# Layer norm, decayed attention scan, second norm and gated feed-forward with residuals

A Trainium2 kernel in raw Bass, and a series of changes to it. Each change is traced through the code, then its result is given.

The kernel works through 16 sequences of 128 tokens and 256 channels as eight units of two sequences, with two units to a feed-forward group. For each unit the scalar engine forms exponentials of the normalised input, the tensor engine transposes them into PSUM, and the vector engine runs the decayed scans; the pool engine weighs the values of the first units, divides numerator by denominator into `yk` and adds it to `xc`. The result x1 is transposed into a PSUM bank, normalised again, split into the high and low parts `xh` and `xl`, and multiplied by the gate and up weights through the three-slot ring `ps_f`; the gated product is multiplied by the down weights into the accumulator `ps_d`. Each engine runs a fixed list of calls, and explicit semaphores with counted waits order the hand-overs between engines and the reuse of buffers. A check of the low weight bits, published in `flag`, chooses between float32r and float32 matmuls.

## The inputs

The reference program's inputs, by name, type and shape:

~~~text
x: float32 [16, 128, 256]
ctx_2048: float32 [16, 128, 256]
L0_xattn_time_decay: float32 [256]
L0_xattn_time_first: float32 [256]
L0_ffn_gate_w: float32 [704, 256]
L0_ffn_up_w: float32 [704, 256]
L0_ffn_down_w: float32 [256, 704]
L0_ffn_gate_s: float32 [704]
L0_ffn_up_s: float32 [704]
L0_ffn_down_s: float32 [256]
~~~

## The kernel

This version passes the check below.

~~~python
from contextlib import ExitStack
import concourse.bass as bass
from concourse import mybir
ALU = mybir.AluOpType
ACT = mybir.ActivationFunctionType
F32 = mybir.dt.float32
F32R = mybir.dt.float32r
I32 = mybir.dt.int32
U16 = mybir.dt.uint16
BF16 = mybir.dt.bfloat16
P = 128
B, T, C = 16, 128, 256
INTER = 704
CC = C // P
UB = 2
UT = UB * T
UNITS = B // UB
GU = 2
GT = GU * UT
GROUPS = UNITS // GU
SEG = CC * UB
W = SEG * T
FULL = INTER // P
REST = INTER - FULL * P
MC = FULL + 1
GUC = 2 * FULL + 1
SLOTS = 2 * FULL + 1
RING = 3
HALVED = 3
PIECE = 3
HIGH_POOL = ()
FIN_ACT = ()
RSTD_POOL = ()
TAIL = 3 * MC + 2
EPS = 1e-5
SHIFT = 27.0
F_MAX = 55.0
LIFT_TOP = 2 * SHIFT
TOK_UNITS = 4
V_TD, V_TF, V_GS, V_US, V_DS = 0, CC, 2 * CC, 2 * CC + MC, 2 * CC + 2 * MC
V_V0 = V_DS + CC
V_N = V_V0 + CC * B
HS = 4
LN_EXP, SILU = "natural_log_exp_and_others", "silu_and_others"
WGU_N, WD_N = CC * GUC * P, MC * C
assert 2 * REST == P and GT == 512 and W == 512
def build(nc, x_tok, x_ch, v_tok, v_ch, w_gu, w_d, vecs, out_ch):
    with ExitStack() as ctx:
        def sb(name, shape, dt=F32):
            return ctx.enter_context(nc.sbuf_tensor(name, shape, dt))
        def psum(name, shape):
            return ctx.enter_context(nc.psum_tensor(name, shape, F32))
        def sem(name):
            return ctx.enter_context(nc.semaphore(name))
        xt = sb("xt", [P, B, C])
        xc = sb("xc", [P, CC, B * T])
        vt = sb("vt", [P, TOK_UNITS * UB, C])
        vc = sb("vc", [P, CC, (UNITS - TOK_UNITS) * UT])
        wgu = sb("wgu", [P, CC, GUC, P])
        wgu_r = sb("wgu_r", [P, CC, GUC, P], F32R)
        wd = sb("wd", [P, MC, C])
        wd_r = sb("wd_r", [P, MC, C], F32R)
        vec = sb("vec", [P, V_N])
        ident = sb("ident", [P, P])
        ones = sb("ones", [P, 1])
        epsc = sb("epsc", [P, 1])
        mhalf = sb("mhalf", [P, GU * UB])
        decay = sb("decay", [P, SEG, T])
        edc = sb("edc", [P, CC])
        dcol = sb("dcol", [P, CC])
        tfc = sb("tfc", [P, CC])
        fcol = sb("fcol", [P, CC])
        lift = sb("lift", [P, 1])
        elift = sb("elift", [P, 1])
        junk = sb("junk", [P, WD_N], BF16)
        wsum = sb("wsum", [P, CC + 1])
        flag = sb("flag", [1, 1], I32)
        st1 = sb("st1", [P, B, 6])
        mv1 = sb("mv1", [P, B, 2])
        lv1 = sb("lv1", [P, B])
        rs1 = sb("rs1", [P, B])
        mr1 = sb("mr1", [P, B])
        nb1 = sb("nb1", [P, B])
        ek = sb("ek", [P, B, C])
        sbe = sb("sbe", [P, 2, SEG, T])
        sbp = sb("sbp", [P, 2, SEG, T])
        den = sb("den", [P, 2, SEG, T])
        num = sb("num", [P, 2, SEG, T])
        rden = sb("rden", [P, 2, SEG, T])
        yk = sb("yk", [P, 2, SEG, T])
        st2 = sb("st2", [P, B, 6])
        mv2 = sb("mv2", [P, B, 2])
        ve2 = sb("ve2", [P, B])
        rs2 = sb("rs2", [P, B])
        mr2 = sb("mr2", [P, B])
        nb2 = sb("nb2", [P, B])
        nt = sb("nt", [P, 2, UB, C])
        xh = sb("xh", [P, 2, CC, GT], F32R)
        xl = sb("xl", [P, 2, CC, GT], F32R)
        sil = sb("sil", [P, 2, GT])
        h = sb("h", [P, HS, GT])
        hh = sb("hh", [P, FULL, GT], F32R)
        hl = sb("hl", [P, FULL, GT], F32R)
        hx = sb("hx", [P, GT], F32R)
        dsc = sb("dsc", [P, 2, CC, GT])
        ps_a = psum("ps_a", [P, SEG, T])
        ps_b = psum("ps_b", [P, SEG, T])
        ps_x = psum("ps_x", [P, W])
        ps_f = psum("ps_f", [P, RING, GT])
        ps_d = psum("ps_d", [P, CC, GT])
        s_vec = sem("s_vec")
        s_xt = [sem(f"s_xt{u}") for u in range(UNITS)]
        s_vt = [sem(f"s_vt{k}") for k in range(GU + GROUPS - 1)]
        s_xc = [sem(f"s_xc{g}") for g in range(GROUPS)]
        s_wgu, s_wd, s_wgur, s_wdr, s_out = (sem(n) for n in ("s_wgu", "s_wd", "s_wgur", "s_wdr", "s_out"))
        s_const, s_ident, s_ones, s_zero = (sem(n) for n in ("s_const", "s_ident", "s_ones", "s_zero"))
        s_edc, s_dcol, s_tfc, s_f, s_decay, s_lift = (sem(n) for n in (
            "s_edc", "s_dcol", "s_tfc", "s_f", "s_decay", "s_lift"))
        s_wsum, s_wcnt, s_flag = (sem(n) for n in ("s_wsum", "s_wcnt", "s_flag"))
        s_st1, s_mv1, s_lv1, s_rs1, s_ve1, s_rs1p, s_mr1, s_nb1, s_ek = (sem(n) for n in (
            "s_st1", "s_mv1", "s_lv1", "s_rs1", "s_ve1", "s_rs1p", "s_mr1", "s_nb1", "s_ek"))
        s_pk, s_eT, s_pT, s_mp, s_se, s_sp = (sem(n) for n in ("s_pk", "s_eT", "s_pT", "s_mp", "s_se", "s_sp"))
        s_den, s_num, s_ln, s_rd, s_y, s_v0, s_x1 = (sem(n) for n in (
            "s_den", "s_num", "s_ln", "s_rd", "s_y", "s_v0", "s_x1"))
        s_x1T, s_st2, s_mv2, s_ve2, s_rs2a, s_rs2, s_mr2, s_nb2, s_nt, s_nT, s_xh, s_xl = (sem(n) for n in (
            "s_x1T", "s_st2", "s_mv2", "s_ve2", "s_rs2a", "s_rs2", "s_mr2", "s_nb2", "s_nt", "s_nT", "s_xh", "s_xl"))
        s_gate, s_up, s_sil, s_h, s_hh, s_hhp, s_hl, s_hx, s_dn, s_fin, s_set, s_res = (sem(n) for n in (
            "s_gate", "s_up", "s_sil", "s_h", "s_hh", "s_hhp", "s_hl", "s_hx", "s_dn", "s_fin", "s_set", "s_res"))
        s_tail = [sem(f"s_tail{c}") for c in range(CC)]
        def seqs(u):
            return slice(u * UB, (u + 1) * UB)
        def pair(u):
            return (seqs(u), u + 1) if u < GU else (slice((u - 1) * UB, (u + 1) * UB), u // GU + GU)
        def v_load(u):
            return u if u < GU else u // GU + GU - 1
        def unit_cols(u):
            return slice(u * UT, (u + 1) * UT)
        def later(t, u):
            return t[:, :, unit_cols(u)].rearrange("p c (b t) -> p c b t", t=T)[:, :, :, 1:T]
        def x1_bank(u):
            return ps_d[:, 0, :] if u == 1 else ps_x[:, :]
        def slot(n, part):
            g, m = divmod(n, MC)
            return g * SLOTS + 2 * m + (part if m < FULL else 0)
        def wait_slot_free(eng, i):
            if i < RING:
                return
            g, k = divmod(i - RING, SLOTS)
            n = g * MC + k // 2
            if k == 2 * FULL:
                eng.wait_ge(s_hx, g + 1)
            elif k % 2 == 0:
                eng.wait_ge(s_sil, n + 1)
            else:
                eng.wait_ge(s_h, n + 1)
        def wait_high(eng, n):
            k = sum(i <= n for i in HIGH_POOL)
            if n in HIGH_POOL:
                eng.wait_ge(s_hhp, k)
            else:
                eng.wait_ge(s_hh, n + 1 - k)
        def wait_finished(eng, g):
            if g in FIN_ACT:
                eng.wait_ge(s_set, CC * (FIN_ACT.index(g) + 1))
            else:
                eng.wait_ge(s_fin, CC * (g + 1 - len([i for i in FIN_ACT if i < g])))
        def wait_low(eng, n):
            g, m = divmod(n, MC)
            if m < FULL:
                eng.wait_ge(s_hl, FULL * g + m + 1)
            else:
                eng.wait_ge(s_hx, g + 1)
        block = ctx.enter_context(nc.Block())
        @block.sync
        def _(sp):
            def load_x(u):
                sp.dma_start(xt[:, seqs(u), :], x_tok[seqs(u), :, :].rearrange("b t c -> t b c")).then_inc(s_xt[u], 16)
            def load_v(k):
                g = k - GU + 1
                if k < GU or g < TOK_UNITS // GU:
                    bs = seqs(k) if k < GU else slice(g * GU * UB, (g + 1) * GU * UB)
                    sp.dma_start(vt[:, bs, :], v_tok[bs, :, :].rearrange("b t c -> t b c")).then_inc(s_vt[k], 16)
                else:
                    o = (g - TOK_UNITS // GU) * GT
                    sp.dma_start(vc[:, :, o:o + GT], v_ch[:, o:o + GT].rearrange("(k p) n -> p k n", p=P)).then_inc(s_vt[k], 16)
            def load_res(g):
                ts = slice(g * GT, (g + 1) * GT)
                sp.dma_start(xc[:, :, ts], x_ch[:, ts].rearrange("(k p) n -> p k n", p=P)).then_inc(s_xc[g], 16)
            load_x(0); load_x(1); load_x(2); load_x(3); load_v(0); load_v(1)
            sp.dma_start(wgu[:, :, :, :].rearrange("p c m n -> p (c m n)"), w_gu).then_inc(s_wgu, 16)
            sp.dma_start(wd[:, :, :].rearrange("p m n -> p (m n)"), w_d).then_inc(s_wd, 16)
            load_res(0); load_v(2); load_x(4); load_x(5); load_v(3); load_res(1)
            load_x(6); load_x(7); load_v(4); load_res(2); load_res(3)
            for g in range(GROUPS):
                for c in range(CC):
                    if g in FIN_ACT:
                        sp.wait_ge(s_res, FIN_ACT.index(g) + 1)
                    else:
                        sp.wait_ge(s_fin, CC * (g - len([i for i in FIN_ACT if i < g])) + c + 1)
                    sp.dma_start(out_ch[c * P:(c + 1) * P, g * GT:(g + 1) * GT],
                                 xc[:, c, g * GT:(g + 1) * GT]).then_inc(s_out, 16)
            sp.wait_ge(s_out, 16 * GROUPS * CC)
        @block.gpsimd
        def _(pool):
            nc.gpsimd.memset(epsc[:, :], EPS).then_inc(s_const, 1)
            nc.gpsimd.memset(mhalf[:, :], -0.5).then_inc(s_const, 1)
            nc.gpsimd.memset(ident[:, :], 0.0).then_inc(s_const, 1)
            pool.wait_ge(s_const, 3)
            nc.gpsimd.affine_select(out=ident[:, :], in_=ident[:, :], compare_op=ALU.not_equal, fill=1.0,
                                    base=0, pattern=[[-1, P]], channel_multiplier=1).then_inc(s_ident, 1)
            def bias1(u):
                q, k = pair(u)
                if u in RSTD_POOL:
                    i = RSTD_POOL.index(u) + 1
                    pool.wait_ge(s_mv1, u + 1)
                    nc.gpsimd.tensor_scalar(lv1[:, q], mv1[:, q, 1], 1.0, EPS, ALU.mult, ALU.add).then_inc(s_ve1, 1)
                    pool.wait_ge(s_ve1, i)
                    nc.gpsimd.tensor_tensor(rs1[:, q], lv1[:, q], mhalf[:, :], ALU.pow).then_inc(s_rs1p, 1)
                    pool.wait_ge(s_rs1p, i)
                else:
                    pool.wait_ge(s_rs1, k - sum(i < u for i in RSTD_POOL))
                nc.gpsimd.tensor_tensor(mr1[:, q], mv1[:, q, 0], rs1[:, q], ALU.mult).then_inc(s_mr1, 1)
                pool.wait_ge(s_mr1, k)
                nc.gpsimd.tensor_scalar(nb1[:, q], mr1[:, q], -1.0, -SHIFT, ALU.mult, ALU.add).then_inc(s_nb1, 1)
            def weigh(u):
                pool.wait_ge(s_ek, u + 1)
                pool.wait_ge(s_vt[v_load(u)], 16)
                nc.gpsimd.tensor_tensor(vt[:, seqs(u), :], vt[:, seqs(u), :], ek[:, seqs(u), :], ALU.mult).then_inc(s_pk, 1)
            def first(g):
                pool.wait_ge(s_vec, 16)
                pool.wait_ge(s_xc[g], 16)
                nb = GU * UB
                x0 = xc[:, :, g * GT:(g + 1) * GT].rearrange("p c (b t) -> p c b t", t=T)[:, :, :, 0]
                v0 = vec[:, V_V0:V_N].rearrange("p (c b) -> p c b", c=CC)[:, :, g * nb:(g + 1) * nb]
                nc.gpsimd.tensor_tensor(x0, x0, v0, ALU.add).then_inc(s_v0, 1)
            def divide(u):
                pool.wait_ge(s_num, u + 1)
                pool.wait_ge(s_rd, u + 1)
                if u >= 2:
                    pool.wait_ge(s_x1, u - 1)
                nc.gpsimd.tensor_tensor(yk[:, u % 2, :, 1:T], num[:, u % 2, :, 1:T], rden[:, u % 2, :, 1:T],
                                        ALU.mult).then_inc(s_y, 1)
            def add_y(u):
                pool.wait_ge(s_y, u + 1)
                pool.wait_ge(s_v0, u // GU + 1)
                nc.gpsimd.tensor_tensor(later(xc, u), later(xc, u),
                                        yk[:, u % 2, :, 1:T].rearrange("p (c b) t -> p c b t", c=CC),
                                        ALU.add).then_inc(s_x1, 1)
            def rstd2(u):
                if u < GU:
                    pool.wait_ge(s_rs2a, u + 1)
                else:
                    pool.wait_ge(s_mv2, u + 1)
                    nc.gpsimd.tensor_scalar(ve2[:, seqs(u)], mv2[:, seqs(u), 1], 1.0, EPS, ALU.mult, ALU.add).then_inc(s_ve2, 1)
                    pool.wait_ge(s_ve2, u + 1)
                    nc.gpsimd.tensor_tensor(rs2[:, seqs(u)], ve2[:, seqs(u)], mhalf[:, 0:UB], ALU.pow).then_inc(s_rs2, 1)
                    pool.wait_ge(s_rs2, u - GU + 1)
                nc.gpsimd.tensor_tensor(mr2[:, seqs(u)], mv2[:, seqs(u), 0], rs2[:, seqs(u)], ALU.mult).then_inc(s_mr2, 1)
                pool.wait_ge(s_mr2, u + 1)
                nc.gpsimd.tensor_scalar(nb2[:, seqs(u)], mr2[:, seqs(u)], -1.0, 0.0, ALU.mult, ALU.add).then_inc(s_nb2, 1)
            def whi(i):
                if i < 4:
                    pool.wait_ge(s_wgu, 16)
                    q = slice(PIECE * i, min(PIECE * (i + 1), GUC))
                    nc.gpsimd.tensor_copy(wgu_r[:, :, q, :].rearrange("p c m n -> p c (m n)"),
                                          wgu[:, :, q, :].rearrange("p c m n -> p c (m n)")).then_inc(s_wgur, 1)
                else:
                    pool.wait_ge(s_wd, 16)
                    q = slice((i - 4) * (MC // 2), (i - 3) * (MC // 2))
                    nc.gpsimd.tensor_copy(wd_r[:, q, :], wd[:, q, :]).then_inc(s_wdr, 1)
            def low_h(n):
                g, m = divmod(n, MC)
                wait_high(pool, n)
                if g >= 1:
                    pool.wait_ge(s_dn, CC * (n - MC + 1))
                nc.gpsimd.tensor_tensor(hl[:, m, :], h[:, n % HS, :], hh[:, m, :].bitcast(F32),
                                        ALU.subtract).then_inc(s_hl, 1)
            def high_h(n):
                g, m = divmod(n, MC)
                pool.wait_ge(s_h, n + 1)
                if g >= 1:
                    pool.wait_ge(s_dn, CC * (n - MC + 1))
                nc.gpsimd.tensor_copy(hh[:, m, :], h[:, n % HS, :]).then_inc(s_hhp, 1)
            def add_res(g):
                pool.wait_ge(s_x1, GU * (g + 1))
                pool.wait_ge(s_set, CC * (FIN_ACT.index(g) + 1))
                ts = slice(g * GT, (g + 1) * GT)
                nc.gpsimd.tensor_tensor(xc[:, :, ts], xc[:, :, ts], dsc[:, FIN_ACT.index(g) % 2, :, :], ALU.add).then_inc(s_res, 1)
            bias1(0); weigh(0); bias1(1); bias1(3); weigh(1); divide(0); first(0); add_y(0); divide(1); add_y(1)
            whi(0); weigh(2); rstd2(0); bias1(5); rstd2(1); whi(4); weigh(3); first(1); divide(2); add_y(2); whi(1)
            whi(2); divide(3); rstd2(2); whi(3); low_h(0); add_y(3); low_h(1); low_h(2); first(2); whi(5); low_h(3)
            rstd2(3); bias1(7); low_h(4); divide(4); add_y(4); rstd2(4); divide(5); add_y(5); low_h(6); low_h(7)
            rstd2(5); low_h(8); first(3); divide(6); add_y(6); low_h(9); low_h(10); rstd2(6); divide(7); add_y(7)
            low_h(12); low_h(13); rstd2(7); low_h(14); low_h(15); low_h(16); low_h(18); low_h(19); low_h(20)
            low_h(21); low_h(22)
        @block.scalar
        def _(act):
            def tables(name):
                nc.scalar.preload_act_table_set(name)
            act.dma_start(vec[:, :], vecs).then_inc(s_vec, 16)
            tables(LN_EXP)
            act.wait_ge(s_vec, 16)
            nc.scalar.activation(edc[:, :], vec[:, V_TD:V_TD + CC], ACT.Exp).then_inc(s_edc, 1)
            act.wait_ge(s_edc, 1)
            nc.scalar.activation(dcol[:, :], edc[:, :], ACT.Exp, scale=-1.0).then_inc(s_dcol, 1)
            act.wait_ge(s_tfc, 1)
            nc.scalar.activation(fcol[:, :], tfc[:, :], ACT.Exp).then_inc(s_f, 1)
            def elift_():
                act.wait_ge(s_lift, 3)
                nc.scalar.activation(elift[:, :], lift[:, :], ACT.Exp).then_inc(s_f, 1)
            def rstd1(u):
                act.wait_ge(s_mv1, u + 1)
                if u == 0:
                    act.wait_ge(s_const, 3)
                q, k = pair(u)
                nc.scalar.activation(lv1[:, q], mv1[:, q, 1], ACT.Ln, bias=epsc[:, 0:1]).then_inc(s_lv1, 1)
                act.wait_ge(s_lv1, k - sum(i < u for i in RSTD_POOL))
                nc.scalar.activation(rs1[:, q], lv1[:, q], ACT.Exp, scale=-0.5).then_inc(s_rs1, 1)
            def expk(u):
                act.wait_ge(s_xt[u], 16)
                act.wait_ge(s_nb1, u + 1 if u < GU else u // GU + GU)
                for b in range(u * UB, (u + 1) * UB):
                    last = nc.scalar.activation(ek[:, b, :], xt[:, b, :], ACT.Exp, scale=rs1[:, b:b + 1], bias=nb1[:, b:b + 1])
                last.then_inc(s_ek, 1)
            def log_den(u):
                act.wait_ge(s_den, u + 1)
                if u == 0:
                    act.wait_ge(s_f, 2)
                if u >= 2:
                    act.wait_ge(s_y, u - 1)
                nc.scalar.activation(rden[:, u % 2, :, 1:T], den[:, u % 2, :, 1:T], ACT.Ln, scale=elift[:, 0:1]).then_inc(s_ln, 1)
            def recip(u):
                act.wait_ge(s_ln, u + 1)
                d = rden[:, u % 2, :, 1:T]
                nc.scalar.activation(d, d, ACT.Exp, scale=-1.0, bias=lift[:, 0:1]).then_inc(s_rd, 1)
            def rstd2a(u):
                act.wait_ge(s_mv2, u + 1)
                nc.scalar.activation(ve2[:, seqs(u)], mv2[:, seqs(u), 1], ACT.Ln, bias=epsc[:, 0:1]).then_inc(s_ve2, 1)
                act.wait_ge(s_ve2, u + 1)
                nc.scalar.activation(rs2[:, seqs(u)], ve2[:, seqs(u)], ACT.Exp, scale=-0.5).then_inc(s_rs2a, 1)
            def norm2(u):
                act.wait_ge(s_nb2, u + 1)
                if u >= 2:
                    act.wait_ge(s_nT, u - 1)
                for b in range(UB):
                    q = u * UB + b
                    last = nc.scalar.activation(nt[:, u % 2, b, :], x1_bank(u)[:, b * C:(b + 1) * C], ACT.Identity,
                                                scale=rs2[:, q:q + 1], bias=nb2[:, q:q + 1])
                last.then_inc(s_nt, 1)
            def high_n(u):
                g = u // GU
                act.wait_ge(s_nT, u + 1)
                if g >= 2:
                    act.wait_ge(s_gate, MC * (g - 1))
                    act.wait_ge(s_up, FULL * (g - 1))
                o = (u % GU) * UT
                nc.scalar.activation(xh[:, g % 2, :, o:o + UT], x1_bank(u).rearrange("p (c n) -> p c n", c=CC),
                                     ACT.Copy).then_inc(s_xh, 1)
            def wcheck(k):
                act.wait_ge(s_wgu if k < CC else s_wd, 16)
                raw = wgu[:, k, :, :].rearrange("p m n -> p (m n)") if k < CC else wd[:, :, :].rearrange("p m n -> p (m n)")
                n = GUC * P if k < CC else WD_N
                low = raw.bitcast(U16).rearrange("p (n two) -> p n two", two=2)[:, :, 0]
                if k:
                    act.wait_ge(s_wsum, k)
                nc.scalar.activation(junk[:, 0:n], low, ACT.Copy, accum_out=wsum[:, k:k + 1]).then_inc(s_wsum, 1)
            def silu(n):
                g, m = divmod(n, MC)
                act.wait_ge(s_gate, n + 1)
                if n >= 2:
                    act.wait_ge(s_h, n - 1)
                f = ps_f[:, slot(n, 0) % RING, :]
                if m < FULL:
                    nc.scalar.activation(sil[:, n % 2, :], f, ACT.Silu, scale=vec[:, V_GS + m:V_GS + m + 1]).then_inc(s_sil, 1)
                else:
                    nc.scalar.activation(sil[REST:P, n % 2, :], f[0:REST, :], ACT.Silu,
                                         scale=vec[0:REST, V_GS + m:V_GS + m + 1]).then_inc(s_sil, 1)
            def high_h(n):
                g, m = divmod(n, MC)
                act.wait_ge(s_h, n + 1)
                if g >= 1:
                    act.wait_ge(s_dn, CC * (n - MC + 1))
                if m < FULL:
                    nc.scalar.activation(hh[:, m, :], h[:, n % HS, :], ACT.Copy).then_inc(s_hh, 1)
                else:
                    nc.scalar.activation(hx[REST:P, :], ps_f[REST:P, slot(n, 1) % RING, :], ACT.Copy).then_inc(s_hh, 1)
            def settle(g):
                k = FIN_ACT.index(g)
                if k >= 2:
                    act.wait_ge(s_res, k - 1)
                for c in range(CC):
                    act.wait_ge(s_dn, CC * (MC * (g + 1) - 1) + c + 1)
                    nc.scalar.activation(dsc[:, k % 2, c, :], ps_d[:, c, :], ACT.Copy, scale=vec[:, V_DS + c:V_DS + c + 1]).then_inc(s_set, 1)
            rstd1(0); expk(0); elift_(); rstd1(1); expk(1); rstd1(3); log_den(0); expk(2); recip(0); wcheck(0)
            log_den(1); recip(1); wcheck(1); wcheck(2); log_den(2); recip(2); expk(3); rstd2a(0); rstd1(5); rstd2a(1)
            norm2(0); norm2(1); expk(4); high_n(0); log_den(3); high_n(1); expk(5); recip(3); tables(SILU); silu(0)
            silu(1); high_h(0); norm2(2); silu(2); high_h(1); silu(3); high_h(2); high_n(2); silu(4); high_h(3)
            silu(5); tables(LN_EXP); log_den(4); rstd1(7); high_h(4); recip(4); norm2(3); expk(6); high_n(3); expk(7)
            log_den(5); high_h(5); recip(5); tables(SILU); silu(6); silu(7); norm2(4); high_h(6); silu(8); high_n(4)
            high_h(7); silu(9); tables(LN_EXP); log_den(6); recip(6); high_h(8); norm2(5); tables(SILU); silu(10)
            high_n(5); high_h(9); silu(11); high_h(10); silu(12); high_h(11); tables(LN_EXP); log_den(7); recip(7)
            tables(SILU); silu(13); norm2(6); silu(14); high_n(6); high_h(12); silu(15); high_h(13); high_h(14)
            high_h(15); silu(16); norm2(7); silu(17); high_n(7); high_h(16); high_h(17); silu(18); silu(19)
            high_h(18); silu(20); high_h(19); silu(21); high_h(20); high_h(21); silu(22); silu(23); high_h(22)
            high_h(23)
        @block.vector
        def _(dve):
            nc.vector.memset(decay[:, :, :], 0.0).then_inc(s_zero, 1)
            nc.vector.memset(ones[:, :], 1.0).then_inc(s_ones, 1)
            dve.wait_ge(s_vec, 16)
            nc.vector.tensor_scalar(tfc[:, :], vec[:, V_TF:V_TF + CC], F_MAX, None, ALU.min).then_inc(s_tfc, 1)
            dve.wait_ge(s_tfc, 1)
            def lift_():
                nc.vector.tensor_scalar(lift[:, :], tfc[:, 0:1], tfc[:, 1:2], None, ALU.max).then_inc(s_lift, 1)
                dve.wait_ge(s_lift, 1)
                nc.vector.tensor_scalar(lift[:, :], lift[:, :], -1.0, LIFT_TOP, ALU.mult, ALU.add).then_inc(s_lift, 1)
                dve.wait_ge(s_lift, 2)
                nc.vector.tensor_scalar(lift[:, :], lift[:, :], SHIFT, None, ALU.min).then_inc(s_lift, 1)
            def decay_():
                dve.wait_ge(s_zero, 1)
                dve.wait_ge(s_dcol, 1)
                for c in range(CC):
                    cols = decay[:, c * UB:(c + 1) * UB, 1:T]
                    last = nc.vector.tensor_scalar(cols, cols, dcol[:, c:c + 1], None, ALU.add)
                last.then_inc(s_decay, 1)
            def publish():
                dve.wait_ge(s_wcnt, 1)
                nc.vector.tensor_scalar(flag[:, :], ps_d[0:1, 1, 0:1], 0.0, None, ALU.is_gt).then_inc(s_flag, 1)
            def stats1(u):
                dve.wait_ge(s_xt[u], 16)
                for b in range(u * UB, (u + 1) * UB):
                    last = nc.vector.bn_stats(st1[:, b, :], xt[:, b, :])
                last.then_inc(s_st1, 1)
            def aggr1(u):
                dve.wait_ge(s_st1, u + 1)
                for b in range(u * UB, (u + 1) * UB):
                    last = nc.vector.bn_aggr(mv1[:, b, :], st1[:, b, :])
                last.then_inc(s_mv1, 1)
            def mulp(u):
                dve.wait_ge(s_eT, u + 1)
                dve.wait_ge(s_vt[v_load(u)], 16)
                dve.wait_ge(s_num, u)
                o = (u - TOK_UNITS) * UT
                nc.vector.tensor_tensor(ps_b[:, :, :].rearrange("p (c b) t -> p c (b t)", c=CC),
                                        ps_a[:, :, :].rearrange("p (c b) t -> p c (b t)", c=CC), vc[:, :, o:o + UT],
                                        ALU.mult).then_inc(s_mp, 1)
            def scan_e(u):
                if u == 0:
                    dve.wait_ge(s_decay, 1)
                if u >= 2:
                    dve.wait_ge(s_den, u - 1)
                dve.wait_ge(s_eT, u + 1)
                nc.vector.tensor_tensor_scan(sbe[:, u % 2, :, :].rearrange("p q t -> p (q t)"),
                                             decay[:, :, :].rearrange("p q t -> p (q t)"),
                                             ps_a[:, :, :].rearrange("p q t -> p (q t)"), 0.0, ALU.mult, ALU.add).then_inc(s_se, 1)
            def scan_p(u):
                if u >= 2:
                    dve.wait_ge(s_num, u - 1)
                if u < TOK_UNITS:
                    dve.wait_ge(s_pT, u + 1)
                else:
                    dve.wait_ge(s_mp, u - TOK_UNITS + 1)
                nc.vector.tensor_tensor_scan(sbp[:, u % 2, :, :].rearrange("p q t -> p (q t)"),
                                             decay[:, :, :].rearrange("p q t -> p (q t)"),
                                             ps_b[:, :, :].rearrange("p q t -> p (q t)"), 0.0, ALU.mult, ALU.add).then_inc(s_sp, 1)
            def denom(u):
                if u == 0:
                    dve.wait_ge(s_f, 1)
                if u >= 2:
                    dve.wait_ge(s_ln, u - 1)
                if u >= TOK_UNITS:
                    dve.wait_ge(s_mp, u - TOK_UNITS + 1)
                dve.wait_ge(s_se, u + 1)
                for c in range(CC):
                    q = slice(c * UB, (c + 1) * UB)
                    last = nc.vector.scalar_tensor_tensor(den[:, u % 2, q, 1:T], ps_a[:, q, 1:T], fcol[:, c:c + 1],
                                                          sbe[:, u % 2, q, 0:T - 1], ALU.mult, ALU.add)
                last.then_inc(s_den, 1)
            def numer(u):
                if u >= 2:
                    dve.wait_ge(s_y, u - 1)
                dve.wait_ge(s_sp, u + 1)
                for c in range(CC):
                    q = slice(c * UB, (c + 1) * UB)
                    last = nc.vector.scalar_tensor_tensor(num[:, u % 2, q, 1:T], ps_b[:, q, 1:T], fcol[:, c:c + 1],
                                                          sbp[:, u % 2, q, 0:T - 1], ALU.mult, ALU.add)
                last.then_inc(s_num, 1)
            def stats2(u):
                dve.wait_ge(s_x1T, u + 1)
                for b in range(UB):
                    last = nc.vector.bn_stats(st2[:, u * UB + b, :], x1_bank(u)[:, b * C:(b + 1) * C])
                last.then_inc(s_st2, 1)
            def aggr2(u):
                dve.wait_ge(s_st2, u + 1)
                for b in range(u * UB, (u + 1) * UB):
                    last = nc.vector.bn_aggr(mv2[:, b, :], st2[:, b, :])
                last.then_inc(s_mv2, 1)
            def low_n(u):
                g = u // GU
                dve.wait_ge(s_xh, u + 1)
                if g >= 2:
                    dve.wait_ge(s_gate, MC * (g - 1))
                    dve.wait_ge(s_up, FULL * (g - 1))
                o = (u % GU) * UT
                nc.vector.tensor_tensor(xl[:, g % 2, :, o:o + UT], x1_bank(u).rearrange("p (c n) -> p c n", c=CC),
                                        xh[:, g % 2, :, o:o + UT].bitcast(F32), ALU.subtract).then_inc(s_xl, 1)
            def gated(n):
                g, m = divmod(n, MC)
                dve.wait_ge(s_sil, n + 1)
                if m < FULL:
                    dve.wait_ge(s_up, FULL * g + m + 1)
                else:
                    dve.wait_ge(s_gate, n + 1)
                if m < FULL and n >= HS and (n - HS) % MC < FULL:
                    wait_high(dve, n - HS)
                    wait_low(dve, n - HS)
                r = slice(0, P) if m < FULL else slice(REST, P)
                up = ps_f[r, slot(n, 1) % RING, :]
                nc.vector.scalar_tensor_tensor(h[:, n % HS, :] if m < FULL else up, up, vec[r, V_US + m:V_US + m + 1],
                                               sil[r, n % 2, :], ALU.mult, ALU.mult).then_inc(s_h, 1)
            def low_rest(n):
                wait_high(dve, n)
                if n >= MC:
                    dve.wait_ge(s_dn, CC * (n - MC + 1))
                nc.vector.tensor_tensor(hx[0:REST, :], ps_f[REST:P, slot(n, 1) % RING, :], hx[REST:P, :].bitcast(F32),
                                        ALU.subtract).then_inc(s_hx, 1)
            def residual(g, c):
                ts = slice(g * GT, (g + 1) * GT)
                nc.vector.scalar_tensor_tensor(xc[:, c, ts], ps_d[:, c, :], vec[:, V_DS + c:V_DS + c + 1],
                                               xc[:, c, ts], ALU.mult, ALU.add).then_inc(s_fin, 1)
            def finish(g):
                dve.wait_ge(s_x1, GU * (g + 1))
                for c in range(CC):
                    dve.wait_ge(s_dn, CC * (MC * (g + 1) - 1) + c + 1)
                    residual(g, c)
            def finish_c(c):
                dve.wait_ge(s_x1, UNITS)
                dve.wait_ge(s_tail[c], 1)
                residual(GROUPS - 1, c)
            lift_(); stats1(0); aggr1(0); stats1(1); stats1(2); decay_(); aggr1(1); aggr1(2); stats1(3); scan_e(0)
            aggr1(3); denom(0); scan_p(0); scan_e(1); numer(0); denom(1); scan_p(1); scan_e(2); numer(1); denom(2)
            stats1(4); stats1(5); stats2(0); aggr1(4); aggr1(5); aggr2(0); stats2(1); publish(); aggr2(1); scan_e(3)
            scan_p(2); denom(3); numer(2); stats1(6); low_n(0); scan_p(3); low_n(1); numer(3); stats2(2); mulp(4)
            aggr2(2); gated(0); gated(1); scan_p(4); scan_e(4); gated(2); stats1(7); gated(3); low_n(2); numer(4)
            denom(4); aggr1(6); stats2(3); aggr1(7); aggr2(3); gated(4); gated(5); mulp(5); scan_e(5); scan_p(5)
            denom(5); low_n(3); numer(5); stats2(4); low_rest(5); aggr2(4); scan_e(6); gated(6); mulp(6); gated(7)
            finish(0); low_n(4); denom(6); stats2(5); aggr2(5); gated(8); gated(9); scan_p(6); numer(6); scan_e(7)
            low_n(5); gated(10); gated(11); mulp(7); stats2(6); denom(7); low_rest(11); gated(12); aggr2(6); scan_p(7)
            numer(7); gated(13); finish(1); low_n(6); gated(14); stats2(7); aggr2(7); gated(15); gated(16); gated(17)
            low_n(7); low_rest(17); gated(18); gated(19); finish(2); gated(20); gated(21); gated(22); gated(23)
            low_rest(23); finish_c(0); finish_c(1)
        @block.tensor
        def _(pe):
            def e_T(u):
                pe.wait_ge(s_ek, u + 1)
                if u >= 1:
                    pe.wait_ge(s_den, u)
                for c in range(CC):
                    for b in range(UB):
                        last = nc.tensor.transpose(ps_a[:, c * UB + b, :], ek[:, u * UB + b, c * P:(c + 1) * P], ident[:, :])
                last.then_inc(s_eT, 1)
            def p_T(u):
                pe.wait_ge(s_pk, u + 1)
                if u >= 1:
                    pe.wait_ge(s_num, u)
                for c in range(CC):
                    for b in range(UB):
                        last = nc.tensor.transpose(ps_b[:, c * UB + b, :], vt[:, u * UB + b, c * P:(c + 1) * P], ident[:, :])
                last.then_inc(s_pT, 1)
            def x1_T(u):
                pe.wait_ge(s_x1, u + 1)
                if u >= 2:
                    pe.wait_ge(s_xl, u if u > 2 else 1)
                for b in range(UB):
                    for c in range(CC):
                        t0 = u * UT + b * T
                        last = nc.tensor.transpose(x1_bank(u)[:, b * C + c * P:b * C + (c + 1) * P], xc[:, c, t0:t0 + T],
                                                   ident[:, :])
                last.then_inc(s_x1T, 1)
            def n_T(u):
                pe.wait_ge(s_nt, u + 1)
                for b in range(UB):
                    for c in range(CC):
                        last = nc.tensor.transpose(x1_bank(u)[:, c * UT + b * T:c * UT + (b + 1) * T],
                                                   nt[:, u % 2, b, c * P:(c + 1) * P], ident[:, :])
                last.then_inc(s_nT, 1)
            def product(n, part, exact, half=None):
                g, m = divmod(n, MC)
                i = slot(n, part)
                if half == 0:
                    pe.wait_ge(s_xl, 1)
                elif m == 0 and part == 0:
                    pe.wait_ge(s_xl, GU * (g + 1))
                tile = 2 * m + part
                if g == 0:
                    pe.wait_ge(s_wgur, tile // PIECE + 1)
                wait_slot_free(pe, i)
                ts = slice(0, GT) if half is None else slice(half * UT, (half + 1) * UT)
                for c in range(CC):
                    for x in (xh, xl):
                        w, a = (wgu_r[:, c, tile, :], x[:, g % 2, c, ts]) if exact else (
                            wgu[:, c, tile, :], x[:, g % 2, c, ts].bitcast(F32))
                        last = nc.tensor.matmul(ps_f[:, i % RING, ts], w, a, start=c == 0 and x is xh,
                                                stop=c == CC - 1 and x is xl)
                if half != 0:
                    last.then_inc((s_gate, s_up)[part], 1)
            def down_(n, exact, chunks):
                g, m = divmod(n, MC)
                if g == 0:
                    pe.wait_ge(s_wdr, m // (MC // 2) + 1)
                if m == 0 and g >= 1:
                    wait_finished(pe, g - 1)
                wait_low(pe, n)
                acts = (hh[:, m, :], hl[:, m, :]) if m < FULL else (hx[:, :],)
                for c in chunks:
                    for i, a in enumerate(acts):
                        cs = slice(c * P, (c + 1) * P)
                        last = nc.tensor.matmul(ps_d[:, c, :], wd_r[:, m, cs] if exact else wd[:, m, cs],
                                                a if exact else a.bitcast(F32),
                                                start=m == 0 and i == 0, stop=m == MC - 1 and i == len(acts) - 1)
                    if n < TAIL:
                        last.then_inc(s_dn, 1)
                    elif n == GROUPS * MC - 1:
                        last.then_inc(s_tail[c], 1)
            def warm(k):
                for _ in range(k):
                    nc.tensor.matmul(ps_f[:, RING - 1, 0:P], ident[:, :], ident[:, :], start=True, stop=True)
            def count():
                pe.wait_ge(s_ones, 1)
                pe.wait_ge(s_wsum, CC + 1)
                for k in range(CC + 1):
                    last = nc.tensor.matmul(ps_d[0:1, 1, 0:1], ones[:, :], wsum[:, k:k + 1], start=k == 0, stop=k == CC)
                last.then_inc(s_wcnt, 1)
            def rest_of_program(exact):
                def gate(n):
                    product(n, 0, exact, 1 if slot(n, 0) < HALVED else None)
                def up(n):
                    product(n, 1, exact, 1 if slot(n, 1) < HALVED else None)
                def gatea(n):
                    product(n, 0, exact, 0)
                def upa(n):
                    product(n, 1, exact, 0)
                def down(n):
                    down_(n, exact, range(CC) if n < TAIL else (0,))
                def downb(n):
                    down_(n, exact, (1,))
                warm(2); n_T(0); warm(1); n_T(1); e_T(4); p_T(3); gatea(0); upa(0); gatea(1); x1_T(2); gate(0); gate(1); up(0); up(1)
                gate(2); gate(3); up(2); up(3); n_T(2); gate(4); gate(5); x1_T(3); down(0); up(4); e_T(5); down(1)
                down(2); down(3); n_T(3); down(4); e_T(6); x1_T(4); gate(6); up(6); gate(7); down(5); up(7); gate(8)
                n_T(4); gate(9); up(8); x1_T(5); down(6); up(9); e_T(7); gate(10); gate(11); down(7); n_T(5); up(10)
                down(8); gate(12); x1_T(6); up(12); down(9); up(13); down(10); gate(13); gate(14); down(11); up(14)
                n_T(6); gate(15); up(15); x1_T(7); up(16); gate(16); down(12); gate(17); down(13); n_T(7); down(14)
                down(15); gate(18); down(16); gate(19); up(18); up(19); down(17); gate(20); gate(21); up(20); up(21)
                down(18); gate(22); up(22); gate(23); down(19); down(20); downb(20); down(21); downb(21); down(22)
                downb(22); down(23); downb(23)
            pe.wait_ge(s_ident, 1)
            warm(12); e_T(0); warm(5); p_T(0); warm(5); e_T(1); warm(8); p_T(1); e_T(2); warm(8); x1_T(0); warm(8)
            warm(4); x1_T(1); count(); e_T(3); warm(2); p_T(2)
            pe.wait_ge(s_wgu, 16)
            pe.wait_ge(s_wd, 16)
            pe.wait_ge(s_flag, 1)
            found = pe.value_load(flag[0:1, 0:1], min_val=0, max_val=1)
            with pe.If(found < 1):
                rest_of_program(True)
            with pe.Else():
                rest_of_program(False)
            pe.nop()
def kernel(x, ctx_2048, L0_xattn_time_decay, L0_xattn_time_first, L0_ffn_gate_w, L0_ffn_up_w, L0_ffn_down_w,
           L0_ffn_gate_s, L0_ffn_up_s, L0_ffn_down_s):
    import numpy as np
    import concourse.bacc as bacc
    from concourse.bass_utils import run_bass_kernel_spmd
    x, v = np.asarray(x), np.asarray(ctx_2048)
    cut = FULL * P
    def tiles(w, n):
        return w.reshape(n, P, -1).transpose(1, 0, 2)
    gT, uT = np.asarray(L0_ffn_gate_w).T, np.asarray(L0_ffn_up_w).T
    full = np.stack([gT[:, :cut].reshape(C, FULL, P), uT[:, :cut].reshape(C, FULL, P)], axis=2).reshape(C, 2 * cut)
    gu = np.concatenate([full, gT[:, cut:], uT[:, cut:]], axis=1)
    dT = np.asarray(L0_ffn_down_w).T
    dT = np.concatenate([dT[:cut], dT[cut:], dT[cut:]], axis=0)
    gs, us = np.asarray(L0_ffn_gate_s), np.asarray(L0_ffn_up_s)
    cols = [np.asarray(L0_xattn_time_decay), np.asarray(L0_xattn_time_first), np.concatenate([gs, gs[cut:]]),
            np.concatenate([us, us[cut:]]), np.asarray(L0_ffn_down_s)]
    vecs = np.concatenate([a.reshape(-1, P) for a in cols], axis=0).T
    v0 = v[:, 0, :].T.reshape(CC, P, B).transpose(1, 0, 2).reshape(P, CC * B)
    nt = TOK_UNITS * UB
    arrays = {
        "x_tok": x,
        "x_ch": x.reshape(B * T, C).T,
        "v_tok": v[:nt],
        "v_ch": v[nt:].reshape((B - nt) * T, C).T,
        "w_gu": tiles(gu, CC).reshape(P, WGU_N),
        "w_d": tiles(dT, MC).reshape(P, WD_N),
        "vecs": np.concatenate([vecs, v0], axis=1),
    }
    arrays = {k: np.ascontiguousarray(a) for k, a in arrays.items()}
    nc = bacc.Bacc("TRN2", target_bir_lowering=False, num_devices=1)
    args = [nc.dram_tensor(k, a.shape, F32, kind="ExternalInput").ap() for k, a in arrays.items()]
    out = nc.dram_tensor("out_ch", (C, B * T), F32, kind="ExternalOutput").ap()
    build(nc, *args, out)
    r = run_bass_kernel_spmd(nc, [arrays], core_ids=[0])
    return np.ascontiguousarray(r.results[0]["out_ch"].T).reshape(B, T, C)
~~~

## The check

Each version is built for the chip and then run in the instruction-level simulator with its race detector on. The run must end, and the outputs must be finite and agree with the reference within bounds. A version can fail by a data race (a PSUM bank conflict among them), a semaphore race, a deadlock, NaN or inf, wrong values, a read of memory that it has not written, or a refusal by the build. The simulator fills memory that was never written with NaN and refuses most reads of bytes that still belong to an earlier tile.

## Change 1, to the kernel above

This one passes the check and is taken as given; a later change starts from it.

~~~diff
--- before.py
+++ after.py
@@ -120,8 +120,8 @@
         s_st1, s_mv1, s_lv1, s_rs1, s_ve1, s_rs1p, s_mr1, s_nb1, s_ek = (sem(n) for n in (
             "s_st1", "s_mv1", "s_lv1", "s_rs1", "s_ve1", "s_rs1p", "s_mr1", "s_nb1", "s_ek"))
         s_pk, s_eT, s_pT, s_mp, s_se, s_sp = (sem(n) for n in ("s_pk", "s_eT", "s_pT", "s_mp", "s_se", "s_sp"))
-        s_den, s_num, s_ln, s_rd, s_y, s_v0, s_x1 = (sem(n) for n in (
-            "s_den", "s_num", "s_ln", "s_rd", "s_y", "s_v0", "s_x1"))
+        s_den, s_num, s_ln, s_rd, s_y, s_yv, s_v0, s_x1 = (sem(n) for n in (
+            "s_den", "s_num", "s_ln", "s_rd", "s_y", "s_yv", "s_v0", "s_x1"))
         s_x1T, s_st2, s_mv2, s_ve2, s_rs2a, s_rs2, s_mr2, s_nb2, s_nt, s_nT, s_xh, s_xl = (sem(n) for n in (
             "s_x1T", "s_st2", "s_mv2", "s_ve2", "s_rs2a", "s_rs2", "s_mr2", "s_nb2", "s_nt", "s_nT", "s_xh", "s_xl"))
         s_gate, s_up, s_sil, s_h, s_hh, s_hhp, s_hl, s_hx, s_dn, s_fin, s_set, s_res = (sem(n) for n in (
@@ -186,10 +186,11 @@
             def load_res(g):
                 ts = slice(g * GT, (g + 1) * GT)
                 sp.dma_start(xc[:, :, ts], x_ch[:, ts].rearrange("(k p) n -> p k n", p=P)).then_inc(s_xc[g], 16)
-            load_x(0); load_x(1); load_x(2); load_x(3); load_v(0); load_v(1)
-            sp.dma_start(wgu[:, :, :, :].rearrange("p c m n -> p (c m n)"), w_gu).then_inc(s_wgu, 16)
-            sp.dma_start(wd[:, :, :].rearrange("p m n -> p (m n)"), w_d).then_inc(s_wd, 16)
-            load_res(0); load_v(2); load_x(4); load_x(5); load_v(3); load_res(1)
+            def load_wgu():
+                sp.dma_start(wgu[:, :, :, :].rearrange("p c m n -> p (c m n)"), w_gu).then_inc(s_wgu, 16)
+            def load_wd():
+                sp.dma_start(wd[:, :, :].rearrange("p m n -> p (m n)"), w_d).then_inc(s_wd, 16)
+            load_x(0); load_x(1); load_x(2); load_x(3); load_v(0); load_v(1); load_wgu(); load_wd(); load_res(0); load_v(2); load_x(4); load_x(5); load_v(3); load_res(1)
             load_x(6); load_x(7); load_v(4); load_res(2); load_res(3)
             for g in range(GROUPS):
                 for c in range(CC):
~~~

## Change 2, on top of change 1

~~~diff
--- before.py
+++ after.py
@@ -26,6 +26,8 @@
 GUC = 2 * FULL + 1
 SLOTS = 2 * FULL + 1
 RING = 3
+YB = 3
+X1_PE = 2
 HALVED = 3
 PIECE = 3
 HIGH_POOL = ()
@@ -87,7 +89,7 @@
         den = sb("den", [P, 2, SEG, T])
         num = sb("num", [P, 2, SEG, T])
         rden = sb("rden", [P, 2, SEG, T])
-        yk = sb("yk", [P, 2, SEG, T])
+        yk = sb("yk", [P, YB, SEG, T])
         st2 = sb("st2", [P, B, 6])
         mv2 = sb("mv2", [P, B, 2])
         ve2 = sb("ve2", [P, B])
@@ -227,6 +229,10 @@
                 pool.wait_ge(s_ek, u + 1)
                 pool.wait_ge(s_vt[v_load(u)], 16)
                 nc.gpsimd.tensor_tensor(vt[:, seqs(u), :], vt[:, seqs(u), :], ek[:, seqs(u), :], ALU.mult).then_inc(s_pk, 1)
+            def lead(u):
+                pool.wait_ge(s_vec, 16)
+                v0 = vec[:, V_V0:V_N].rearrange("p (c b) -> p c b", c=CC)[:, :, seqs(u)]
+                nc.gpsimd.tensor_copy(yk[:, u % YB, :, 0].rearrange("p (c b) -> p c b", c=CC), v0).then_inc(s_yv, 1)
             def first(g):
                 pool.wait_ge(s_vec, 16)
                 pool.wait_ge(s_xc[g], 16)
@@ -237,16 +243,25 @@
             def divide(u):
                 pool.wait_ge(s_num, u + 1)
                 pool.wait_ge(s_rd, u + 1)
-                if u >= 2:
-                    pool.wait_ge(s_x1, u - 1)
-                nc.gpsimd.tensor_tensor(yk[:, u % 2, :, 1:T], num[:, u % 2, :, 1:T], rden[:, u % 2, :, 1:T],
+                if u >= YB:
+                    pool.wait_ge(s_x1, u - YB + 1)
+                    if u - YB < X1_PE:
+                        pool.wait_ge(s_x1T, u - YB + 1)
+                nc.gpsimd.tensor_tensor(yk[:, u % YB, :, 1:T], num[:, u % 2, :, 1:T], rden[:, u % 2, :, 1:T],
                                         ALU.mult).then_inc(s_y, 1)
             def add_y(u):
                 pool.wait_ge(s_y, u + 1)
-                pool.wait_ge(s_v0, u // GU + 1)
-                nc.gpsimd.tensor_tensor(later(xc, u), later(xc, u),
-                                        yk[:, u % 2, :, 1:T].rearrange("p (c b) t -> p c b t", c=CC),
-                                        ALU.add).then_inc(s_x1, 1)
+                if u < X1_PE:
+                    pool.wait_ge(s_yv, u + 1)
+                    pool.wait_ge(s_xc[u // GU], 16)
+                    xs = xc[:, :, unit_cols(u)]
+                    nc.gpsimd.tensor_tensor(xs, xs, yk[:, u % YB, :, :].rearrange("p (c b) t -> p c (b t)", c=CC),
+                                            ALU.add).then_inc(s_x1, 1)
+                else:
+                    pool.wait_ge(s_v0, u // GU + 1 - X1_PE // GU)
+                    nc.gpsimd.tensor_tensor(later(xc, u), later(xc, u),
+                                            yk[:, u % YB, :, 1:T].rearrange("p (c b) t -> p c b t", c=CC),
+                                            ALU.add).then_inc(s_x1, 1)
             def rstd2(u):
                 if u < GU:
                     pool.wait_ge(s_rs2a, u + 1)
@@ -287,7 +302,7 @@
                 pool.wait_ge(s_set, CC * (FIN_ACT.index(g) + 1))
                 ts = slice(g * GT, (g + 1) * GT)
                 nc.gpsimd.tensor_tensor(xc[:, :, ts], xc[:, :, ts], dsc[:, FIN_ACT.index(g) % 2, :, :], ALU.add).then_inc(s_res, 1)
-            bias1(0); weigh(0); bias1(1); bias1(3); weigh(1); divide(0); first(0); add_y(0); divide(1); add_y(1)
+            lead(0); lead(1); bias1(0); bias1(1); weigh(0); bias1(3); weigh(1); divide(0); divide(1); add_y(0); add_y(1)
             whi(0); weigh(2); rstd2(0); bias1(5); rstd2(1); whi(4); weigh(3); first(1); divide(2); add_y(2); whi(1)
             whi(2); divide(3); rstd2(2); whi(3); low_h(0); add_y(3); low_h(1); low_h(2); first(2); whi(5); low_h(3)
             rstd2(3); bias1(7); low_h(4); divide(4); add_y(4); rstd2(4); divide(5); add_y(5); low_h(6); low_h(7)
@@ -577,6 +592,17 @@
                         t0 = u * UT + b * T
                         last = nc.tensor.transpose(x1_bank(u)[:, b * C + c * P:b * C + (c + 1) * P], xc[:, c, t0:t0 + T],
                                                    ident[:, :])
+                last.then_inc(s_x1T, 1)
+            def x_T(u):
+                pe.wait_ge(s_xt[u], 16)
+                nc.tensor.matmul(x1_bank(u), ident[:, :], xt[:, seqs(u), :].rearrange("p b c -> p (b c)"), start=True, stop=False)
+            def y_T(u):
+                pe.wait_ge(s_y, u + 1)
+                pe.wait_ge(s_yv, u + 1)
+                for b in range(UB):
+                    for c in range(CC):
+                        last = nc.tensor.matmul(x1_bank(u)[:, b * C + c * P:b * C + (c + 1) * P], yk[:, u % YB, c * UB + b, :],
+                                                ident[:, :], start=False, stop=b == UB - 1 and c == CC - 1)
                 last.then_inc(s_x1T, 1)
             def n_T(u):
                 pe.wait_ge(s_nt, u + 1)
~~~

The change gives yk YB slots, has lead fill column 0 for two units whose add_y becomes full-width, drops first(0), reorders the pool's opening calls, and defines x_T and y_T. Two things are to be checked: whether add_y's s_v0 thresholds match the remaining first calls, and whether each yk slot is fully written before add_y reads it and free before divide rewrites it.

With `first(0)` gone the pool calls `first(1)`, `first(2)` and `first(3)`, so s_v0 equals g after `first(g)`. `pool.wait_ge(s_v0, u // GU + 1 - X1_PE // GU)` asks for 1 at units 2 and 3, 2 at units 4 and 5, and 3 at units 6 and 7, and each `first(u // 2)` stands earlier in the list. Units 0 and 1 get v0 through column 0 of `yk` instead.

`lead(0)` and `lead(1)` fill column 0 of slots 0 and 1; `divide` fills columns 1 to 127. `add_y(0)` and `add_y(1)` wait for s_y and s_yv at u + 1 and `s_xc[0]` at 16 before reading all 128 columns. Later units read only `1:T` of slot `u % YB`, which their own `divide` wrote.

A slot is reused from unit 3 on, after s_x1 reaches u - 2, the count of `add_y(u - 3)`. Units 3 and 4 also need s_x1T at 1 and 2, from `x1_T(0)` and `x1_T(1)`, whose `add_y` calls precede. `divide(1)` before `add_y(0)` closes no circle: `p_T(1)` and `e_T(2)` precede `x1_T(0)`. `bias1(1)` before `weigh(0)` closes none either: the `rstd1(1)` it waits for needs no call that waits for s_pk.

Verdict: it passes the check.

Result: the version passed the check.

## Change 3, on top of change 2

~~~diff
--- before.py
+++ after.py
@@ -614,17 +614,18 @@
             def product(n, part, exact, half=None):
                 g, m = divmod(n, MC)
                 i = slot(n, part)
-                if half == 0:
-                    pe.wait_ge(s_xl, 1)
-                elif m == 0 and part == 0:
-                    pe.wait_ge(s_xl, GU * (g + 1))
+                units = 1 if half == 0 else GU * (g + 1)
+                if half == 0 or m == 0:
+                    pe.wait_ge(s_xh, units)
                 tile = 2 * m + part
                 if g == 0:
                     pe.wait_ge(s_wgur, tile // PIECE + 1)
                 wait_slot_free(pe, i)
                 ts = slice(0, GT) if half is None else slice(half * UT, (half + 1) * UT)
-                for c in range(CC):
-                    for x in (xh, xl):
+                for x in (xh, xl):
+                    if x is xl and (half == 0 or m == 0):
+                        pe.wait_ge(s_xl, units)
+                    for c in range(CC):
                         w, a = (wgu_r[:, c, tile, :], x[:, g % 2, c, ts]) if exact else (
                             wgu[:, c, tile, :], x[:, g % 2, c, ts].bitcast(F32))
                         last = nc.tensor.matmul(ps_f[:, i % RING, ts], w, a, start=c == 0 and x is xh,
@@ -681,8 +682,8 @@
                 down(18); gate(22); up(22); gate(23); down(19); down(20); downb(20); down(21); downb(21); down(22)
                 downb(22); down(23); downb(23)
             pe.wait_ge(s_ident, 1)
-            warm(12); e_T(0); warm(5); p_T(0); warm(5); e_T(1); warm(8); p_T(1); e_T(2); warm(8); x1_T(0); warm(8)
-            warm(4); x1_T(1); count(); e_T(3); warm(2); p_T(2)
+            warm(12); e_T(0); warm(5); p_T(0); warm(5); x_T(0); e_T(1); x_T(1); p_T(1); e_T(2); warm(8); y_T(0); warm(8)
+            warm(4); y_T(1); count(); e_T(3); warm(2); p_T(2)
             pe.wait_ge(s_wgu, 16)
             pe.wait_ge(s_wd, 16)
             pe.wait_ge(s_flag, 1)
~~~

The change replaces the first two x1_T calls with x_T and y_T, which accumulate in PSUM, and makes product run its xh matmuls before waiting on s_xl for xl. Two things are to be checked: whether x_T's result in x1_bank stays intact and accumulable until y_T adds yk, and whether product's s_xh and s_xl waits cover every column its matmuls read.

`x_T(u)` is one 512-column matmul with `start=True`; it fills the bank `ps_x` for unit 0 and the bank `ps_d[:, 0, :]` for unit 1. By the Trainium skill (PSUM), a starting matmul clears written bits only in its own bank, and a matmul without it adds where the bit is set. Up to each `y_T` the tensor list otherwise writes `ps_a`, `ps_b` and, through `warm`, `ps_f`; `count()` uses `ps_d` bank 1 after `y_T(1)`. The four matmuls of `y_T` have `start=False` and disjoint 128-column blocks, so they add to x. `stats2` waits for s_x1T, which `y_T` raises, and `divide(3)` and `divide(4)` wait for it before rewriting slots 0 and 1.

In `product` the half 0 calls read unit 0's columns and wait for s_xh, then s_xl, at 1. `gate(0)` has m == 0 and waits for 2 of each; `gate(1)` and `up(1)` follow it in the tensor queue. `gate(6)`, `gate(12)` and `gate(18)` open their groups with waits for 4, 6 and 8. `start` still falls on the first matmul, `xh` with c == 0.

Verdict: it passes the check.

Result: the version passed the check.

## Change 4, on top of change 2

~~~diff
--- before.py
+++ after.py
@@ -243,11 +243,9 @@
             def divide(u):
                 pool.wait_ge(s_num, u + 1)
                 pool.wait_ge(s_rd, u + 1)
-                if u >= YB:
-                    pool.wait_ge(s_x1, u - YB + 1)
-                    if u - YB < X1_PE:
-                        pool.wait_ge(s_x1T, u - YB + 1)
-                nc.gpsimd.tensor_tensor(yk[:, u % YB, :, 1:T], num[:, u % 2, :, 1:T], rden[:, u % 2, :, 1:T],
+                if u >= 2:
+                    pool.wait_ge(s_x1, u - 1)
+                nc.gpsimd.tensor_tensor(yk[:, u % 2, :, 1:T], num[:, u % 2, :, 1:T], rden[:, u % 2, :, 1:T],
                                         ALU.mult).then_inc(s_y, 1)
             def add_y(u):
                 pool.wait_ge(s_y, u + 1)
@@ -614,17 +612,18 @@
             def product(n, part, exact, half=None):
                 g, m = divmod(n, MC)
                 i = slot(n, part)
-                if half == 0:
-                    pe.wait_ge(s_xl, 1)
-                elif m == 0 and part == 0:
-                    pe.wait_ge(s_xl, GU * (g + 1))
+                units = 1 if half == 0 else GU * (g + 1)
+                if half == 0 or m == 0:
+                    pe.wait_ge(s_xh, units)
                 tile = 2 * m + part
                 if g == 0:
                     pe.wait_ge(s_wgur, tile // PIECE + 1)
                 wait_slot_free(pe, i)
                 ts = slice(0, GT) if half is None else slice(half * UT, (half + 1) * UT)
-                for c in range(CC):
-                    for x in (xh, xl):
+                for x in (xh, xl):
+                    if x is xl and (half == 0 or m == 0):
+                        pe.wait_ge(s_xl, units)
+                    for c in range(CC):
                         w, a = (wgu_r[:, c, tile, :], x[:, g % 2, c, ts]) if exact else (
                             wgu[:, c, tile, :], x[:, g % 2, c, ts].bitcast(F32))
                         last = nc.tensor.matmul(ps_f[:, i % RING, ts], w, a, start=c == 0 and x is xh,
@@ -681,8 +680,8 @@
                 down(18); gate(22); up(22); gate(23); down(19); down(20); downb(20); down(21); downb(21); down(22)
                 downb(22); down(23); downb(23)
             pe.wait_ge(s_ident, 1)
-            warm(12); e_T(0); warm(5); p_T(0); warm(5); e_T(1); warm(8); p_T(1); e_T(2); warm(8); x1_T(0); warm(8)
-            warm(4); x1_T(1); count(); e_T(3); warm(2); p_T(2)
+            warm(12); e_T(0); warm(5); p_T(0); warm(5); x_T(0); e_T(1); x_T(1); p_T(1); e_T(2); warm(8); y_T(0); warm(8)
+            warm(4); y_T(1); count(); e_T(3); warm(2); p_T(2)
             pe.wait_ge(s_wgu, 16)
             pe.wait_ge(s_wd, 16)
             pe.wait_ge(s_flag, 1)
~~~

The change makes divide index yk by u % 2 and guard the slot by s_x1 alone, forms the first two units' x1 with x_T and y_T, and splits product's wait between s_xh and s_xl. Two things are to be checked: whether y_T has finished reading a yk slot before divide rewrites it, and whether add_y reads the slot that divide wrote for that unit.

`y_T(0)` and `y_T(1)` read slots 0 and 1, which `divide(2)` and `divide(3)` now rewrite behind `pool.wait_ge(s_x1, u - 1)`. In the pool's list `rstd2(0)` and `rstd2(1)` precede `divide(2)`, and the Trainium skill (PSUM) calls GpSimd's queue strict FIFO. `rstd2(1)` waits for s_rs2a at 2, which needs s_mv2 at 2 and so s_x1T at 2, raised by the last matmul of `y_T(1)`. Both reads are finished before either rewrite.

`yk` has YB = 3 slots. `lead(0)` and `lead(1)` write column 0 of slots 0 and 1, and `divide` writes columns 1 to 127 of slot `u % 2`, always 0 or 1. `add_y` reads slot `u % YB`. Units 0 and 1 agree. For unit 2, `divide(2)` writes slot 0 and raises s_y to 3, `first(1)` has raised s_v0 to 1, and `add_y(2)` then reads `1:T` of slot 2, which was never written.

Unit 3 would read slot 0, holding unit 2's quotient, but `add_y(2)` precedes `add_y(3)`. `add_y(2)` would add whatever those bytes hold to `xc`.

Verdict: it reads memory that it has not written, or goes out of bounds.

Result: the version read memory that it had not written, or went out of bounds.

~~~text
RuntimeError: Attempt to read data for sbuf tensor yk (id: 41) accessed memory that's uninitialized
~~~
